# A change to a kernel

A Trainium2 kernel in raw Bass. Each change is traced through the code before it is run; then its result is given, and at the end why.

## The inputs

From the reference program:

~~~python
kernel_name = 'mk_gnn_ffn_d1_gnn_r32_15f210'
~~~

The reference program's inputs, by name, type and shape:

~~~text
x: float32 [256, 768]
src: int32 [8192]
dst: int32 [8192]
L0_gnn_W1: float32 [768, 6144]
L0_gnn_a_src1: float32 [8, 768]
L0_gnn_a_dst1: float32 [8, 768]
L0_gnn_b1: float32 [6144]
L0_gnn_W2: float32 [6144, 768]
L0_gnn_a_src2: float32 [1, 768]
L0_gnn_a_dst2: float32 [1, 768]
L0_gnn_b2: float32 [768]
L0_ffn_attn_q: float32 [4, 768, 768]
L0_ffn_attn_k: float32 [4, 768, 768]
L0_ffn_attn_v: float32 [4, 768, 768]
L0_ffn_attn_o: float32 [4, 768, 768]
L0_ffn_ffn_wi: float32 [4, 768, 96]
L0_ffn_ffn_wo: float32 [4, 96, 768]
L0_ffn_ln1: float32 [4, 768]
L0_ffn_ln2: float32 [4, 768]
L0_ffn_ln_f: float32 [768]
L0_ffn_rel_emb: float32 [32, 12]
L0_ffn_gate_w: float32 [2, 768, 8]
L0_ffn_moe_w1: float32 [2, 8, 768, 96]
L0_ffn_moe_w2: float32 [2, 8, 96, 768]
~~~

## The kernel

This version passes the check below. Parts that the changes do not touch are left out, as marked.

~~~python
from contextlib import ExitStack, contextmanager
import numpy as np
import concourse.bass as bass
from concourse import mybir
F32 = mybir.dt.float32
F32R = mybir.dt.float32r
BF16 = mybir.dt.bfloat16
I32 = mybir.dt.int32
ALU = mybir.AluOpType
ACT = mybir.ActivationFunctionType
AX = mybir.AxisListType.X
P = 128
N = 256
NB = N // P
D = 768
KC = D // P
HALF = D // 2
SLAB = KC * HALF
E = 8192
EC = E // P
GH = 8
L = 4
H = 12
DK = 64
F = 96
NE = 8
NBUCKET = 32
RING = 4
# ... lines 29 to 35 stand in the diff
BIG = 3e38
# ... lines 37 to 44 stand in the diff
        self.eng, self.sem, self.base, self.n = eng, sem, 0, 0
# ... lines 46 to 50 left out
    def loop(self, start, end, per):
        first = self.base + self.n
        with self.eng.Fori(start, end) as it:
            self.base, self.n = it * per + (first - start * per), 0
# ... lines 55 to 61 stand in the diff
            return ctx.enter_context(nc.sbuf_tensor(name, shape, dt))
        def sem(name):
            return ctx.enter_context(nc.semaphore(name))
        raw = sb("raw", [P, RING, SLAB])
        w_hi = sb("w_hi", [P, RING, SLAB], F32R)
        w_lo = sb("w_lo", [P, RING, SLAB], F32R)
        act_hi = sb("act_hi", [P, KC, N], F32R)
        act_lo = sb("act_lo", [P, KC, N], F32R)
# ... lines 70 to 73 left out
        ident = sb("ident", [P, P])
# ... lines 75 to 78 left out
        mv = sb("mv", [P, NB, 2])
# ... lines 80 to 88 stand in the diff
            def gsb(name, shape, dt=F32):
# ... lines 90 to 119 left out
        qT = sb("qT", [P, KC, N])
# ... lines 121 to 132 left out
        gel = qT[:, 0:2, :]
        hidc = qT[:, 2:4, :]
# ... lines 135 to 140 stand in the diff
        tied = sb("tied", [P, NB, NE, NE])
        rank = sb("rank", [P, NB, NE])
        gexp = sb("gexp", [P, NB, NE])
        gden = sb("gden", [P, NB])
        cw = sb("cw", [P, NB, NE])
        bank = [ctx.enter_context(nc.psum_tensor(f"bank{b}", [P, 512], F32)) for b in range(8)]
        dist_dram = nc.dram_tensor("dist_dram", (P, H, REL), F32, kind="Internal").ap()
        x_loaded = sem("x_loaded")
        small_loaded = sem("small_loaded")
        idx_loaded = sem("idx_loaded")
        raw_loaded = [sem(f"raw_loaded{r}") for r in range(RING)]
# ... lines 152 to 155 left out
        pool_const = sem("pool_const")
# ... lines 157 to 163 stand in the diff
        sq_ready = sem("sq_ready")
# ... lines 165 to 167 left out
        rms_row_ready = sem("rms_row_ready")
# ... lines 169 to 209 left out
        o_part = sem("o_part")
# ... lines 211 to 218 stand in the diff
        cw_ready = sem("cw_ready")
# ... lines 220 to 227 left out
        out_part = sem("out_part")
        final_ready = sem("final_ready")
        dve_step = sem("dve_step")
        xv = x.rearrange("(b p) d -> p b d", p=P)
# ... lines 232 to 238 stand in the diff
        def halves(b):
            return bank[b][:, :].rearrange("p (c n) -> p c n", c=2)
        def turned(c):
# ... lines 242 to 247 stand in the diff
        @block.sync
        def _(sp):
            sp.dma_start(res[:, :, :], xv).then_inc(x_loaded, 16)
            sp.dma_start(ident[:, :], ident_in).then_inc(x_loaded, 16)
            for r in range(RING):
# ... lines 253 to 264 stand in the diff
                load_pos(0, pos)
            with sp.Fori(0, L // 2) as it:
                for pos in range(AHEAD, PAIR_SLABS + AHEAD):
                    load_pos(it, pos)
            sp.wait_ge(final_ready, 2)
            sp.dma_start(ov, final[:, :, :]).then_inc(out_stored, 16)
            sp.wait_ge(out_stored, 16)
        @block.gpsimd
        def _(pool):
            pool.dma_start(idx_i[:, 0, :], src.rearrange("(p c) -> p c", p=P)).then_inc(idx_loaded, 16)
            pool.dma_start(idx_i[:, 1, :], dst.rearrange("(p c) -> p c", p=P)).then_inc(idx_loaded, 16)
# ... lines 276 to 279 left out
            def power(n):
                pool.wait_ge(rs_ready, n)
                nc.gpsimd.tensor_tensor(rs_out[:, :], rs_in[:, :], minus_half[:, :], ALU.pow)\
# ... lines 283 to 288 stand in the diff
            pool.dma_start(dist_dram.rearrange("p h r -> h p r"),
                           dist[:, :].unsqueeze(1).to_broadcast([H, P, REL])).then_inc(dist_stored, 16)
# ... lines 291 to 296 stand in the diff
            pool.wait_ge(agg2_full, 4)
            pool.wait_ge(dist_stored, 16)
            skew = bass.AP(tensor=dist_dram.tensor, offset=dist_dram.offset + P - 1,
# ... lines 300 to 310 stand in the diff
            act.dma_start(earlier[:, :, :], earlier_in.partition_broadcast(P)).then_inc(small_loaded, 16)
            def split(k, r, rows=P, n=SLAB, first=False):
                act.wait_ge(raw_loaded[r], 16 * (k + 1))
                if not first:
                    act.wait_ge(slab_used, k * 4 + (r - 3))
                nc.scalar.activation(w_hi[0:rows, r, 0:n], raw[0:rows, r, 0:n], ACT.Copy)\
                    .then_inc(hi_ready, 1)
            def split_pos(it, pos):
                split(it * (PAIR_SLABS // 4) + (GNN_SLABS // 4 + pos // 4), pos % 4, *slab_shape(pos))
# ... lines 320 to 327 left out
            def h_copy(i, g, slab, buf, b):
                half, tok = divmod(g, 2)
                if tok == 0:
                    act.wait_ge(h_part, i * 2 + (half + 1))
                else:
                    act.wait_ge(slab_used, slab + (half + 1))
                nc.scalar.activation(h_nat[:, buf, tok, cols(half)], bank[b][:, 0:HALF], ACT.Copy)\
                    .then_inc(h_ready, 1)
            def row_spread(i):
                act.wait_ge(alpha_ready, i + 1)
                nc.scalar.activation(srcrow[:, :, :],
                                     alpha[:, 0, :].unsqueeze(2).to_broadcast([P, NB, P]),
                                     ACT.Copy).then_inc(row_ready, 1)
# ... lines 341 to 345 left out
            def graph_pT(i):
                act.wait_ge(gpT_full, i + 1)
                nc.scalar.activation(gpT[:, :, :], halves(7), ACT.Copy).then_inc(gpT_ready, 1)
            def elu_bias(i, p):
# ... lines 350 to 352 left out
                for c in range(2):
                    col = i * KC + (2 * p + c)
                    nc.scalar.activation(elu_y[:, p % 2, c, :], halves(6 + p % 2)[:, c, :], ACT.Identity,
                                         bias=b1_sb[:, bass.ds(col, 1)]).then_inc(y_ready, 1)
# ... lines 357 to 373 left out
            def squares(m, g):
                half, tok = divmod(g, 2)
                act.wait_ge(res_ready, (m - 1) * 4 + (g + 1))
# ... lines 377 to 385 stand in the diff
                if row is not None:
                    act.wait_ge(rstd_ready, m + 2)
                    nc.scalar.activation(spread[:, :, :], rs_out[:, :].unsqueeze(2).to_broadcast([P, NB, P]),
                                         ACT.Copy).then_inc(spread_ready, 1)
                    act.wait_ge(row2_full, row)
                    nc.scalar.activation(rms_row[:, :], bank[3][:, 0:N], ACT.Copy).then_inc(rms_row_ready, 1)
# ... lines 392 to 400 left out
            nc.scalar.activation(dist[:, :], bank[0][0:H, 0:REL], ACT.Copy).then_inc(dist_ready, 1)
# ... lines 402 to 407 left out
            for b in range(NB):
                nc.scalar.activation(count[:, b, :], bank[2 + b][:, 0:N], ACT.Copy).then_inc(count_ready, 1)
# ... lines 410 to 447 left out
            def scores_exp(ly, hd):
                b = hd % PB
                act.wait_ge(max_ready, ly * H + (hd + 1))
# ... lines 451 to 454 left out
            def probT_copy(ly, hd):
                act.wait_ge(pT_full, ly * H + (hd + 1))
                if hd >= 2:
                    act.wait_ge(ctx_full, ly * (H // 2) + hd // 2)
                nc.scalar.activation(probT[:, hd % 2], halves(4 + hd % 2), ACT.Copy).then_inc(pT_ready, 1)
            def context_high(ly, j):
                act.wait_ge(ctx_full, ly * (H // 2) + (j + 1))
                nc.scalar.activation(hid_hi[:, j, :], bank[6 + j % 2][:, 0:N], ACT.Copy)\
                    .then_inc(ctx_hi_ready, 1)
            with act.Fori(0, L // 2) as it:
                for par in range(2):
                    ly = it * 2 + par
                    p0 = FIRST_POS[par]
# ... lines 468 to 471 left out
                    for g in range(4):
                        half, tok = divmod(g, 2)
                        if tok == 0:
                            act.wait_ge(v_part, ly * 2 + (half + 1))
                        else:
                            act.wait_ge(slab_used, pair_slab(it, p0 + 4 + half + 1))
                        nc.scalar.activation(v_nat[:, tok, cols(half)], bank[4 + g][:, 0:HALF], ACT.Copy,
# ... lines 479 to 487 stand in the diff
                        probT_copy(ly, hd)
                        if hd + 2 < H:
# ... lines 490 to 492 left out
                    context_high(ly, H // 2 - 1)
# ... lines 494 to 496 left out
                    norm_end(m + 1, ln2(ly), it * 3 + 3 if par == 1 else None)
                    if par == 0:
                        act.wait_ge(slab_used, pair_slab(it, WI_POS[0] + 1))
                        nc.scalar.activation(hid_hi[0:F, KC, :], bank[2][0:F, 0:N], ACT.Relu)\
                            .then_inc(base_hi_ready, 1)
# ... lines 502 to 507 stand in the diff
                    split_pos(it, p0 + 11)
# ... lines 509 to 511 left out
                    for b in range(NB):
                        nc.scalar.activation(cwx[:, b, :].rearrange("p (e f) -> p e f", e=NE),
                                             cw[:, b, :].unsqueeze(2).to_broadcast([P, NE, F]),
                                             ACT.Copy).then_inc(cwx_ready, 1)
# ... lines 516 to 521 left out
                    def expert_high(f):
                        act.wait_ge(weighted_ready, it * KC + (f + 1))
                        nc.scalar.activation(hid_hi[:, f, :], hidc[:, f % 2, :], ACT.Copy)\
                            .then_inc(m_hi_ready, 1)
# ... lines 526 to 537 stand in the diff
            squares(2 * L + 1, 3)
        @block.vector
        def _(dve):
# ... lines 541 to 543 left out
            def split(s, r, rows=P, n=SLAB):
# ... lines 545 to 551 stand in the diff
                for c in range(3 * half, 3 * half + 3):
                    dve.wait_ge(act_hi_ready, m * KC + (3 * half + (3 if c % 3 == 2 else 2)))
                    high = act_hi[:, c, :].bitcast(F32)
                    if weight is None:
                        ins = nc.vector.tensor_tensor(act_lo[:, c, :], turned(c), high, ALU.subtract)
# ... lines 557 to 564 left out
            def layernorm(t, to, n, done):
# ... lines 566 to 574 left out
                for g in range(4):
                    half, b = divmod(g, 2)
                    nc.vector.tensor_scalar(to[:, b, cols(half)], t[:, b, cols(half)], mv[:, b, 0:1],
                                            rs_out[:, b:b + 1], ALU.subtract, ALU.mult).then_inc(done, 1)
# ... lines 579 to 664 left out
            split(3, 3)
            for half in range(2):
                alphas(0, 0, half)
            split(4, 0)
            dve.wait_ge(count_ready, 2)
# ... lines 670 to 676 stand in the diff
            graph_norm(0)
            for half in range(2):
                alphas(1, 1, half)
            split(5, 1)
            with own.loop(0, (GH - 2) // 2, 2 * (2 + 2 + 3)) as it:
                for u in range(2):
                    i = it * 2 + u
                    elu_all(i)
# ... lines 685 to 691 stand in the diff
                    split(i * 4 + 9, 1)
# ... lines 693 to 699 stand in the diff
            for half in range(2):
                alphas(GH, 0, half)
            graph_max(GH)
            split_pos(0, 1)
            graph_norm(GH)
            for g in range(4):
                half, tok = divmod(g, 2)
# ... lines 707 to 715 left out
            def scores_max(ly, hd):
                b = hd % PB
                dve.wait_ge(s_full, ly * H + (hd + 1))
                dve.wait_ge(bias_loaded, 32)
                if hd >= PB:
                    dve.wait_ge(pT_full, ly * H + (hd - PB + 1))
# ... lines 722 to 729 left out
            def scores_norm(ly, hd):
                b = hd % PB
                dve.wait_ge(exp_ready, ly * (2 * H) + (2 * hd + 2))
# ... lines 733 to 737 left out
            def context_low(ly, j):
                dve.wait_ge(ctx_hi_ready, ly * (H // 2) + (j + 1))
# ... lines 740 to 746 stand in the diff
                    t = res[:, tok, cols(half)]
                    if scale:
                        ins = nc.vector.scalar_tensor_tensor(t, bank[g][:, 0:HALF], rs_out[:, tok:tok + 1], t,
                                                             ALU.mult, ALU.add)
# ... lines 751 to 758 stand in the diff
            def gate_weights(it):
                dve.wait_ge(logit_full, it + 1)
                for b in range(NB):
                    ins = nc.vector.tensor_scalar(lg[:, b, :], bank[6][:, b * NE:(b + 1) * NE],
# ... lines 763 to 775 left out
                nc.vector.tensor_tensor(lg[:, :, :], lg[:, :, :],
                                        lmax[:, :].unsqueeze(2).to_broadcast([P, NB, NE]),
                                        ALU.subtract).then_inc(lmax_ready, 1)
# ... lines 779 to 788 left out
            dense = 1 + H + 1
            with own.loop(0, L // 2, 2 * dense + 11) as it:
                for par in range(2):
                    ly = it * 2 + par
# ... lines 793 to 803 stand in the diff
                                dve.wait_ge(slab_used, pair_slab(it, p0 + half + 1))
                            n = 3 * half + c
                            t = qT if n < 6 else kT
# ... lines 807 to 818 stand in the diff
                        scores_norm(ly, hd)
                        if hd + 3 < H:
# ... lines 821 to 823 left out
                    context_low(ly, H // 2 - 1)
                    split_pos(it, p0 + 8)
# ... lines 826 to 833 stand in the diff
                        dve.wait_ge(base_hi_ready, ly + 1)
# ... lines 835 to 841 stand in the diff
                        continue
                    dve.wait_ge(slab_used, pair_slab(it, WI_POS[1] + 1))
                    dve.wait_ge(rms_row_ready, it * 3 + 3)
                    nc.vector.scalar_tensor_tensor(base[0:F, :], bank[2][0:F, 0:N], 0.0, rms_row[0:F, :],
# ... lines 846 to 850 left out
                    def expert_scaled(f):
                        if f % 3 < 2:
                            dve.wait_ge(m_part, it * 4 + (f // 3 * 2 + f % 3 + 1))
                        else:
                            dve.wait_ge(slab_used, pair_slab(it, W1_POS + f // 3 + 1))
# ... lines 856 to 858 left out
                                                ALU.mult).then_inc(scaled_ready, 1)
# ... lines 860 to 866 stand in the diff
                        if f >= 2:
# ... lines 868 to 870 left out
                            .then_inc(weighted_ready, 1)
# ... lines 872 to 889 stand in the diff
                                                        lnf_sb[:, :], ALU.mult, ALU.mult))
# ... lines 891 to 893 left out
        def _(pe):
            def split3(to, a_hi, a_lo, b_hi, b_lo, start, stop):
                nc.tensor.matmul(to, a_hi, b_hi, start=start, stop=False)
                nc.tensor.matmul(to, a_hi, b_lo, start=False, stop=False)
                return nc.tensor.matmul(to, a_lo, b_hi, start=False, stop=stop)
            def part(t, r, c, a, b, width=HALF):
                return t[:, r, c * width + a:c * width + b]
            def by_tokens(g, r, a_hi, a_lo, to, start=True, stop=True, ready=None):
                tok = slice(g % 2 * P, (g % 2 + 1) * P)
# ... lines 903 to 909 left out
            def by_features(to, r, a, b, width=HALF, ready=None, chunks=range(KC)):
                for c in chunks:
                    if ready is not None:
                        ready(c)
                    last = split3(to, part(w_hi, r, c, a, b, width), part(w_lo, r, c, a, b, width),
                                  act_hi[:, c, :], act_lo[:, c, :], c == 0, c == KC - 1)
                return last
            def turn_half(m, half, t):
                for c in range(3 * half, 3 * half + 3):
                    for b in range(NB):
                        last = nc.tensor.transpose(turned(c)[:, b * P:(b + 1) * P],
                                                   t[:, b, c * P:(c + 1) * P], ident[:, :])
                last.then_inc(nxT_full, 1)
# ... lines 923 to 933 stand in the diff
                    last.then_inc(slab_used if tok else h_part, 1)
                    if g == 0 and after_first is not None:
                        after_first()
            def source_row(i, wait_y=True):
                pe.wait_ge(row_ready, i + 1)
                if not (isinstance(i, int) and i == 0) and wait_y:
                    pe.wait_ge(y_ready, i * 6 - 2)
                for b in range(NB):
                    last = nc.tensor.transpose(bank[7][:, b * P:(b + 1) * P], srcrow[:, b, :], ident[:, :])
                last.then_inc(row_full, 1)
            def turn_weights(i):
                pe.wait_ge(gp_ready, i + 1)
                for s in range(NB):
                    for d in range(NB):
                        last = nc.tensor.transpose(halves(7)[:, s, d * P:(d + 1) * P],
                                                   e_sb[:, d, s * P:(s + 1) * P], ident[:, :])
                last.then_inc(gpT_full, 1)
            def aggregate(i, buf):
                pe.wait_ge(gpT_ready, i + 1)
                for p in range(3):
                    if p == 2:
                        pe.wait_ge(y_ready, i * 6 + 2)
                    for c in range(2):
                        for s in range(NB):
                            last = nc.tensor.matmul(halves(6 + p % 2)[:, c, :],
# ... lines 959 to 969 stand in the diff
                    if tok:
                        last.then_inc(slab_used, 1)
                    elif last_head:
                        last.then_inc(h_part, 1)
                    if g == 1 and between is not None:
                        between()
# ... lines 976 to 979 left out
            pe.wait_ge(x_loaded, 32)
# ... lines 981 to 991 stand in the diff
                    for k in range(4):
# ... lines 993 to 996 left out
                    last.then_inc(onehot_used, 1)
# ... lines 998 to 1004 stand in the diff
                nc.tensor.matmul(bank[b][:, 0:HALF], zeros[:, 0:P], zeros[:, 0:HALF], start=True, stop=False)
            turn_weights(0)
            with pe.Fori(0, (GH - 2) // 2) as it:
# ... lines 1008 to 1020 stand in the diff
# ... lines 1021 to 1026 left out
            def scores(ly, j):
                for b in range(2):
                    hd = 2 * j + b
                    rows = slice(b * DK, (b + 1) * DK)
                    if hd >= 4:
                        pe.wait_ge(max_ready, ly * H + (hd - 3))
                    for qb in range(NB):
                        last = nc.tensor.matmul(halves(2 * (j % 2) + b)[:, qb, :],
                                                qT[rows, j, qb * P:(qb + 1) * P], kT[rows, j, :],
                                                start=True, stop=True)
                    last.then_inc(s_full, 1)
            def turn_probs(ly, hd):
                pe.wait_ge(p_ready, ly * H + (hd + 1))
                if hd >= 2:
                    pe.wait_ge(pT_ready, ly * H + (hd - 1))
# ... lines 1042 to 1046 left out
            def context(ly, j):
                if j >= 2:
                    pe.wait_ge(ctx_lo_ready, ly * (H // 2) + (j - 1))
                for b in range(2):
                    hd = 2 * j + b
                    pe.wait_ge(pT_ready, ly * H + (hd + 1))
# ... lines 1053 to 1057 left out
            def row_of_rms(value):
                pe.wait_ge(spread_ready, value)
                for b in range(NB):
                    last = nc.tensor.transpose(bank[3][:, b * P:(b + 1) * P], spread[:, b, :], ident[:, :])
                last.then_inc(row2_full, 1)
            turn_tokens(1, 0)
            with pe.Fori(0, L // 2) as it:
                for par in range(2):
                    ly = it * 2 + par
# ... lines 1067 to 1074 stand in the diff
                    for n in (1, 2):
                        by_features(bank[n][:, 0:N], r, n * P, (n + 1) * P, chunks=early)
                    for n in range(3):
                        last = by_features(bank[n][:, 0:N], r, n * P, (n + 1) * P, chunks=late,
                                           ready=low(m) if n == 0 else None)
                        last.then_inc(slab_used if n == 2 else qk_part, 1)
                        if n == 0:
                            row_of_rms(it * 3 + (par + 1))
# ... lines 1083 to 1089 stand in the diff
                            pe.wait_ge(qk_ready, ly * 12 + (n - 3))
                        last = by_features(bank[n % 4][:, 0:N], (p0 + half) % RING, c * P, (c + 1) * P)
                        last.then_inc(slab_used if c == 2 else qk_part, 1)
# ... lines 1093 to 1099 stand in the diff
                    scores(ly, 0)
# ... lines 1101 to 1155 stand in the diff
                                    for b in range(NB):
                                        last = nc.tensor.transpose(
                                            halves(4 + k // 2)[:, k % 2, b * P:(b + 1) * P],
                                            cwx[:, b, k * P:(k + 1) * P], ident[:, :])
# ... lines 1160 to 1166 stand in the diff
                    for g in range(4):
                        half, tok = divmod(g, 2)
                        ts = slice(tok * P, (tok + 1) * P)
                        to = bank[g][:, 0:HALF]
                        if g == 3:
                            turn_tokens(m + 2, 0)
# ... lines 1173 to 1178 stand in the diff
                        if tok == 0:
                            last.then_inc(out_part, 1)
                        elif par == 1:
                            last.then_inc(slab_used, 1 + half)
                        else:
                            last.then_inc(slab_used if half else out_part, 1)
def kernel(x, src, dst, **w):
# ... lines 1186 to 1190 left out
    def g(name):
        return np.asarray(w[name])
    slabs = np.zeros((SLABS, P, SLAB), np.float32)
    at = 0
    def put(t):
        nonlocal at
        slabs[at:at + len(t), :t.shape[1], :t.shape[2]] = t
        at += len(t)
    W1, W2 = g("L0_gnn_W1"), g("L0_gnn_W2")
    put(columns(W1[:, :D]))
    put(columns(W1[:, D:2 * D]))
    for i in range(GH):
        if i + 2 < GH:
            put(columns(W1[:, (i + 2) * D:(i + 3) * D]))
        put(columns(W2[i * D:(i + 1) * D]))
# ... lines 1206 to 1212 stand in the diff
            put(columns(g("L0_ffn_moe_w2")[m].reshape(NE * F, D)))
        put(g("L0_ffn_ffn_wo")[ly][None])
    far = np.abs(np.arange(-(N - 1), N))
    starts = list(range(1, 8)) + [int(np.ceil(8 * 2 ** (k / 2))) for k in range(8)]
    bucket = sum((far >= s).astype(np.int64) for s in starts) + 16 * (np.arange(-(N - 1), N) > 0)
    buckets = (np.arange(NBUCKET)[:, None] == bucket[None]).astype(np.float32)
    arrays = {
        "x": np.asarray(x), "src": np.asarray(src), "dst": np.asarray(dst), "slabs": slabs,
        "avec": np.stack([g("L0_gnn_a_src1"), g("L0_gnn_a_dst1")], axis=1),
        "a2": np.concatenate([g("L0_gnn_a_src2"), g("L0_gnn_a_dst2")]),
        "b1c": g("L0_gnn_b1").reshape(GH * KC, P).T,
        "b2": g("L0_gnn_b2"),
# ... lines 1225 to 1231 stand in the diff
        "buckets": buckets,
        "earlier": np.tril(np.ones((NE, NE), np.float32), -1),
# ... lines 1234 to 1244 left out
~~~

## The check

Each version is built for the chip and then run in the instruction-level simulator with its race detector on. The run must end, and the outputs must be finite and agree with the reference within bounds. A version can fail by a data race, a semaphore race, a deadlock, NaN or inf, wrong values, a read of memory that it has not written, or a refusal by the build. The simulator fills memory that was never written with NaN and refuses most reads of bytes that still belong to an earlier tile. The race detector takes semaphore waits and drains, with what follows from them, as order. Queue order serves between TensorE's matmuls and transposes, except in the row-tile case below; on another engine it does not order a compute instruction's write after an earlier compute instruction's read, whatever the distance. It also counts as data races, when nothing orders them, two engines on one PSUM bank and 32-partition quadrant, reads included; two matmuls from different row tiles of one tiling mode into one bank and quadrant; and two Pool instructions in which different Q7 cores both read or both write the same 16 partitions, the cores being counted from each operand's start partition. A wait on an engine's compute instruction covers its earlier compute instructions. Most reads of SBUF or PSUM bytes last written under another tensor's name are refused, padding included.

## Change 1, to the kernel above

~~~diff
--- before.py
+++ after.py
@@ -29,7 +29,6 @@
 GNN_SLABS = 4 * GH
 PAIR_SLABS = 24
 SLABS = GNN_SLABS + L // 2 * PAIR_SLABS + 2
-WI_COLS = KC * F
 REL = 2 * N - 1
 BW = REL - P + 1
 MASKED = -1e30
@@ -37,8 +36,10 @@
 FIRST_POS = (0, 10)
 WI_POS = (8, 18)
 WO_POS = (9, 23)
+WI_WIDTH = (F, F + NE)
 W1_POS, W2_POS = 19, 21
 AHEAD = 2
+POOL_SPLITS = ((7, 10, 11), (17, 20, 21, 22, 24, 25))
 PB = 4
 class Chain:
     def __init__(self, eng, sem):
@@ -55,7 +56,7 @@
             yield it
             assert self.n == per, (self.n, per)
         self.base, self.n = first + (end - start) * per, 0
-def build(nc, x, src, dst, slabs, avec, a2, b1c, b2, ln1c, ln2c, lnf, gate, rel, ident_in,
+def build(nc, x, src, dst, slabs, avec, a2, b1c, b2, ln1c, ln2c, lnf, rel, ident_in,
           iota_in, buckets_in, earlier_in, out):
     with ExitStack() as ctx:
         def sb(name, shape, dt=F32):
@@ -80,9 +81,6 @@
         b1_sb = sb("b1_sb", [P, GH * KC])
         ln1_sb = sb("ln1_sb", [P, (L + 1) * KC])
         ln2_sb = sb("ln2_sb", [P, L * KC])
-        gate_sb = sb("gate_sb", [P, L // 2 * KC * NE])
-        gate_hi = sb("gate_hi", [P, KC * NE], F32R)
-        gate_lo = sb("gate_lo", [P, KC * NE], F32R)
         earlier = sb("earlier", [P, NE, NE])
         holds = sb("holds", [P, H + 1])
         with ExitStack() as gctx:
@@ -135,6 +133,7 @@
         base = qT[:, 4, :]
         scaled = kT[:, 0:2, :]
         cwx = v_nat
+        logitT = qT[:, 5, :]
         lg = sb("lg", [P, NB, NE])
         lmax = sb("lmax", [P, NB])
         above = sb("above", [P, NB, NE, NE])
@@ -157,7 +156,7 @@
         rs_ready = sem("rs_ready")
         rstd_ready = sem("rstd_ready")
         hi_ready = sem("hi_ready")
-        lo_ready = sem("lo_ready")
+        lo_ready = [sem(f"lo_ready{r}") for r in range(RING)]
         slab_used = sem("slab_used")
         nx_ready = sem("nx_ready")
         res_ready = sem("res_ready")
@@ -211,8 +210,7 @@
         base_ready = sem("base_ready")
         base_hi_ready = sem("base_hi_ready")
         base_lo_ready = sem("base_lo_ready")
-        gate_hi_ready = sem("gate_hi_ready")
-        gate_lo_ready = sem("gate_lo_ready")
+        logitT_ready = sem("logitT_ready")
         logit_full = sem("logit_full")
         lmax_ready = sem("lmax_ready")
         gexp2_ready = sem("gexp2_ready")
@@ -232,7 +230,7 @@
         ov = out.rearrange("(b p) d -> p b d", p=P)
         def slab_shape(pos):
             if pos in WI_POS:
-                return P, KC * F
+                return P, KC * WI_WIDTH[WI_POS.index(pos)]
             if pos in WO_POS:
                 return F, D
             return P, SLAB
@@ -242,6 +240,8 @@
             return halves(4 + 2 * (c // 3) + c % 3 // 2)[:, c % 3 % 2, :]
         def cols(half):
             return slice(half * HALF, (half + 1) * HALF)
+        def pair_round(it, pos):
+            return it * (PAIR_SLABS // RING) + (GNN_SLABS // RING + pos // RING + 1)
         def pair_slab(it, pos):
             return it * PAIR_SLABS + (GNN_SLABS + pos)
         block = ctx.enter_context(nc.Block())
@@ -253,12 +253,12 @@
                 sp.dma_start(raw[:, r, :], slabs[r]).then_inc(raw_loaded[r], 16)
             with sp.Fori(1, GH) as k:
                 for r in range(RING):
-                    sp.wait_ge(lo_ready, k * 4 + (r - 3))
+                    sp.wait_ge(lo_ready[r], k)
                     sp.dma_start(raw[:, r, :], slabs[k * 4 + r]).then_inc(raw_loaded[r], 16)
             def load_pos(it, pos):
                 rows, n = slab_shape(pos)
                 r = pos % RING
-                sp.wait_ge(lo_ready, pair_slab(it, pos - 3))
+                sp.wait_ge(lo_ready[r], pair_round(it, pos) - 1)
                 sp.dma_start(raw[0:rows, r, 0:n], slabs[pair_slab(it, pos), 0:rows, 0:n])\
                     .then_inc(raw_loaded[r], 16)
             for pos in range(AHEAD):
@@ -283,6 +283,13 @@
                     .then_inc(rstd_ready, 1)
             def head_vectors(i, source):
                 pool.dma_start(av[:, :, :], source.partition_broadcast(P)).then_inc(av_loaded, 16)
+            def split(k, r, hi, rows=P, n=SLAB):
+                pool.wait_ge(hi_ready, hi)
+                nc.gpsimd.tensor_tensor(w_lo[0:rows, r, 0:n], raw[0:rows, r, 0:n],
+                                        w_hi[0:rows, r, 0:n].bitcast(F32), ALU.subtract)\
+                    .then_inc(lo_ready[r], 1)
+            def split_pos(it, pos):
+                split(pair_round(it, pos), pos % RING, pair_slab(it, pos + 1), *slab_shape(pos))
             power(1)
             head_vectors(0, avec[0])
             pool.wait_ge(dist_ready, 1)
@@ -291,6 +298,7 @@
             with pool.Fori(1, GH) as i:
                 pool.wait_ge(alpha_ready, i)
                 head_vectors(i, avec[i])
+                split(i + 1, 3, i * 4 + 4)
             pool.wait_ge(alpha_ready, GH)
             head_vectors(GH, a2)
             power(2)
@@ -300,11 +308,21 @@
                            ap=[[H * REL - 1, P], [REL, H], [1, BW]])
             pool.dma_start(bias[:, :, :], skew).then_inc(bias_loaded, 16)
             pool.dma_start(lnf_sb[:, :], lnf.partition_broadcast(P)).then_inc(bias_loaded, 16)
-            with pool.Fori(0, 2 * L + 1) as n:
-                power(n + 3)
+            power(3)
+            with pool.Fori(0, L // 2) as it:
+                for par in range(2):
+                    for pos in POOL_SPLITS[par][:2]:
+                        split_pos(it, pos)
+                    power(it * 4 + (2 * par + 4))
+                    if par == 0:
+                        power(it * 4 + 5)
+                    for pos in POOL_SPLITS[par][2:]:
+                        split_pos(it, pos)
+                    if par == 1:
+                        power(it * 4 + 7)
         @block.scalar
         def _(act):
-            for t, s_ in ((b1_sb, b1c), (ln1_sb, ln1c), (ln2_sb, ln2c), (gate_sb, gate),
+            for t, s_ in ((b1_sb, b1c), (ln1_sb, ln1c), (ln2_sb, ln2c),
                           (rel_sb, rel), (buckets, buckets_in)):
                 act.dma_start(t[:, :], s_).then_inc(small_loaded, 16)
             act.dma_start(b2_sb[:, :], b2.partition_broadcast(P)).then_inc(small_loaded, 16)
@@ -377,9 +395,10 @@
                 nc.scalar.activation(v_nat[:, tok, cols(half)], res[:, tok, cols(half)], ACT.Square,
                                      accum_out=ssq4[:, tok, half:half + 1]).then_inc(sq_ready, 1)
             def norm_begin(m, weight):
-                for g in range(3):
-                    squares(m, g)
+                squares(m, 0)
+                squares(m, 1)
                 act_high(m, 0, weight)
+                squares(m, 2)
             def norm_end(m, weight, row=None):
                 squares(m, 3)
                 act_high(m, 1, weight)
@@ -479,9 +498,6 @@
                                              scale=rs_out[:, tok:tok + 1]).then_inc(v_ready, 1)
                         if g == 0 or g == 2:
                             split_pos(it, p0 + 6 + half)
-                    if par == 1:
-                        nc.scalar.activation(gate_hi[:, :], gate_sb[:, bass.ds(it * (KC * NE), KC * NE)],
-                                             ACT.Copy).then_inc(gate_hi_ready, 1)
                     scores_exp(ly, 0)
                     scores_exp(ly, 1)
                     for hd in range(H):
@@ -502,6 +518,9 @@
                         split_pos(it, p0 + 11)
                         norm_begin(m + 2, ln1(ly + 1))
                         continue
+                    act.wait_ge(slab_used, pair_slab(it, WI_POS[1] + 1))
+                    nc.scalar.activation(logitT[F:F + NE, :], bank[2][F:F + NE, 0:N], ACT.Copy)\
+                        .then_inc(logitT_ready, 1)
                     act.wait_ge(base_ready, it + 1)
                     nc.scalar.activation(hid_hi[0:F, KC, :], base[0:F, :], ACT.Copy)\
                         .then_inc(base_hi_ready, 1)
@@ -526,12 +545,11 @@
                     expert_gelu(0)
                     expert_gelu(1)
                     split_pos(it, p0 + 12)
+                    split_pos(it, p0 + 13)
                     for f in range(KC):
                         expert_high(f)
                         if f + 2 < KC:
                             expert_gelu(f + 2)
-                        if f == 2:
-                            split_pos(it, p0 + 13)
                     split_pos(it, PAIR_SLABS)
                     split_pos(it, PAIR_SLABS + 1)
                     norm_begin(m + 2, ln1(ly + 1))
@@ -545,7 +563,7 @@
                 dve.wait_ge(hi_ready, s + 1)
                 nc.vector.tensor_tensor(w_lo[0:rows, r, 0:n], raw[0:rows, r, 0:n],
                                         w_hi[0:rows, r, 0:n].bitcast(F32), ALU.subtract)\
-                    .then_inc(lo_ready, 1)
+                    .then_inc(lo_ready[r], 1)
             def split_pos(it, pos):
                 split(pair_slab(it, pos), pos % 4, *slab_shape(pos))
             def act_low(m, half, weight=None):
@@ -670,7 +688,7 @@
             own.link(nc.vector.tensor_scalar(mask[:, :, :], count[:, :, :], 0.0, MASKED, ALU.is_equal,
                                              ALU.mult))
             graph_max(0)
-            dve.wait_ge(small_loaded, 8 * 16)
+            dve.wait_ge(small_loaded, 7 * 16)
             for b in range(NB):
                 ins = nc.vector.tensor_tensor(res[:, b, :], res[:, b, :], b2_sb[:, :], ALU.add)
             own.link(ins)
@@ -685,7 +703,6 @@
                     split(i * 4 + 6, 2)
                     graph_max(i + 1)
                     alphas(i + 2, u, 0)
-                    split(i * 4 + 7, 3)
                     graph_norm(i + 1)
                     split(i * 4 + 8, 0)
                     alphas(i + 2, u, 1)
@@ -693,7 +710,6 @@
             elu_all(GH - 2)
             split(GNN_SLABS - 2, 2)
             graph_max(GH - 1)
-            split(GNN_SLABS - 1, 3)
             graph_norm(GH - 1)
             elu_all(GH - 1)
             split_pos(0, 0)
@@ -740,7 +756,7 @@
                 nc.vector.tensor_tensor(hid_lo[:, j, :], bank[6 + j % 2][:, 0:N],
                                         hid_hi[:, j, :].bitcast(F32), ALU.subtract)\
                     .then_inc(ctx_lo_ready, 1)
-            def add_blocks(m, weight, announced, between=None, scale=False):
+            def add_blocks(m, weight, announced, scale=False):
                 for g, (full, value) in enumerate(announced):
                     half, tok = divmod(g, 2)
                     dve.wait_ge(full, value)
@@ -751,8 +767,6 @@
                     else:
                         ins = nc.vector.tensor_tensor(t, bank[g][:, 0:HALF], t, ALU.add)
                     ins.then_inc(res_ready, 1)
-                    if g == 1 and between is not None:
-                        between()
                     if g == 2:
                         act_low(m, 0, weight)
                 rms_start(m)
@@ -793,11 +807,11 @@
                     p0 = FIRST_POS[par]
                     m = it * 4 + (2 * par + 1)
                     act_low(m, 1, ln1(ly))
+                    dve.wait_ge(rms_row_ready, it * 3 + (par + 1))
                     for half in range(4):
-                        split_pos(it, p0 + 2 + half)
-                        if half == 0:
-                            dve.wait_ge(rms_row_ready, it * 3 + (par + 1))
                         for c in range(3):
+                            if c == 2:
+                                split_pos(it, p0 + 2 + half)
                             if c < 2:
                                 dve.wait_ge(qk_part, ly * 8 + (2 * half + c + 1))
                             else:
@@ -807,12 +821,6 @@
                             nc.vector.tensor_tensor(t[:, n % 6, :], bank[n % 4][:, 0:N], rms_row[:, :],
                                                     ALU.mult).then_inc(qk_ready, 1)
                     split_pos(it, p0 + 6)
-                    split_pos(it, p0 + 7)
-                    if par == 1:
-                        dve.wait_ge(gate_hi_ready, it + 1)
-                        nc.vector.tensor_tensor(gate_lo[:, :], gate_sb[:, bass.ds(it * (KC * NE), KC * NE)],
-                                                gate_hi[:, :].bitcast(F32), ALU.subtract)\
-                            .then_inc(gate_lo_ready, 1)
                     for hd in range(3):
                         scores_max(ly, hd)
                     for hd in range(H):
@@ -826,8 +834,7 @@
                     split_pos(it, p0 + 9)
                     add_blocks(m + 1, ln2(ly),
                                [(o_part, ly * 2 + 1), (slab_used, pair_slab(it, p0 + 7)),
-                                (o_part, ly * 2 + 2), (slab_used, pair_slab(it, p0 + 8))],
-                               lambda: split_pos(it, p0 + 10))
+                                (o_part, ly * 2 + 2), (slab_used, pair_slab(it, p0 + 8))])
                     act_low(m + 1, 1, ln2(ly))
                     dve.wait_ge(rstd_ready, m + 3)
                     if par == 0:
@@ -835,7 +842,6 @@
                         nc.vector.scalar_tensor_tensor(hid_lo[0:F, KC, :], bank[2][0:F, 0:N], 0.0,
                                                        hid_hi[0:F, KC, :].bitcast(F32), ALU.max, ALU.subtract)\
                             .then_inc(base_lo_ready, 1)
-                        split_pos(it, p0 + 11)
                         add_blocks(m + 2, ln1(ly + 1),
                                    [(out_part, it * 5 + 1), (out_part, it * 5 + 2), (out_part, it * 5 + 3),
                                     (slab_used, pair_slab(it, WO_POS[0] + 1))], scale=True)
@@ -860,7 +866,6 @@
                     gate_weights(it)
                     expert_scaled(0)
                     expert_scaled(1)
-                    split_pos(it, p0 + 11)
                     for f in range(KC):
                         dve.wait_ge(cwT_full, it * 3 + (f // 2 + 1))
                         dve.wait_ge(gelu_ready, it * KC + (f + 1))
@@ -872,18 +877,14 @@
                         if f + 2 < KC:
                             expert_scaled(f + 2)
                         if f == 0:
-                            split_pos(it, p0 + 12)
+                            split_pos(it, p0 + 13)
                         dve.wait_ge(m_hi_ready, it * KC + (f + 1))
                         nc.vector.tensor_tensor(hid_lo[:, f, :], hidc[:, f % 2, :],
                                                 hid_hi[:, f, :].bitcast(F32), ALU.subtract)\
                             .then_inc(m_lo_ready, 1)
-                        if f == 2:
-                            split_pos(it, p0 + 13)
-                    split_pos(it, PAIR_SLABS)
                     add_blocks(m + 2, ln1(ly + 1),
                                [(out_part, it * 5 + 4), (slab_used, pair_slab(it, W2_POS + 1)),
-                                (out_part, it * 5 + 5), (slab_used, pair_slab(it, WO_POS[1] + 1))],
-                               lambda: split_pos(it, PAIR_SLABS + 1))
+                                (out_part, it * 5 + 5), (slab_used, pair_slab(it, WO_POS[1] + 1))])
             dve.wait_ge(rstd_ready, 2 * L + 3)
             for b in range(NB):
                 own.link(nc.vector.scalar_tensor_tensor(final[:, b, :], res[:, b, :], rs_out[:, b:b + 1],
@@ -923,11 +924,11 @@
             def turn_tokens(m, half):
                 pe.wait_ge(res_ready, (m - 1) * 4 + (2 * half + 2))
                 turn_half(m, half, res)
-            def features(i, slab, r, after_first=None):
+            def features(i, rnd, r, after_first=None):
                 for g in range(4):
                     half, tok = divmod(g, 2)
                     if tok == 0:
-                        pe.wait_ge(lo_ready, slab + (half + 1))
+                        pe.wait_ge(lo_ready[r + half], rnd)
                     if g >= 2 or not (isinstance(i, int) and i == 0):
                         pe.wait_ge(h_ready, i * 4 + (g - 1))
                     last = by_tokens(g, r + half, act_hi, act_lo, bank[4 + g % 2][:, 0:HALF])
@@ -959,11 +960,11 @@
                                                     h_nat[:, buf, s, (2 * p + c) * P:(2 * p + c + 1) * P],
                                                     gpT[:, s, :], start=s == 0, stop=s == NB - 1)
                     last.then_inc(agg_full, 1)
-            def second_features(i, slab, r, last_head=False, between=None):
+            def second_features(i, rnd, r, last_head=False, between=None):
                 for g in range(4):
                     half, tok = divmod(g, 2)
                     if tok == 0:
-                        pe.wait_ge(lo_ready, slab + (half + 1))
+                        pe.wait_ge(lo_ready[r + half], rnd)
                     ready = (lambda c: pe.wait_ge(hid_lo_ready, i * 3 + (c // 2 + 1))) if g == 0 else None
                     last = by_tokens(g, r + half, hid_hi, hid_lo, bank[g][:, 0:HALF], start=False,
                                      stop=last_head, ready=ready)
@@ -981,11 +982,11 @@
             for half in range(2):
                 pe.wait_ge(nx_ready, 2 * half + 2)
                 turn_half(0, half, h_nat[:, 0])
-            pe.wait_ge(small_loaded, 8 * 16)
+            pe.wait_ge(small_loaded, 7 * 16)
             nc.tensor.matmul(bank[0][0:H, 0:REL], rel_sb[:, :], buckets[:, :], start=True, stop=True)\
                 .then_inc(dist_full, 1)
             pe.wait_ge(act_lo_ready, KC)
-            features(0, 0, 0)
+            features(0, 1, 0)
             with pe.Fori(0, EC // 8) as c:
                 for side in range(2):
                     pe.wait_ge(onehot_ready, c * 2 + (side + 1))
@@ -998,7 +999,7 @@
             for b in range(NB):
                 last = nc.tensor.matmul(bank[2 + b][:, 0:N], zeros[:, 0:P], zeros[:, 0:N], start=False, stop=True)
             last.then_inc(count_full, 1)
-            features(1, 2, 2, after_first=lambda: source_row(0))
+            features(1, 1, 2, after_first=lambda: source_row(0))
             pe.wait_ge(dist_ready, 1)
             pe.wait_ge(count_ready, 2)
             for b in range(4):
@@ -1008,13 +1009,13 @@
                 for u in range(2):
                     i = it * 2 + u
                     aggregate(i, u)
-                    features(i + 2, i * 4 + 4, 0, after_first=lambda: source_row(i + 1))
-                    second_features(i, i * 4 + 6, 2, between=lambda: turn_weights(i + 1))
+                    features(i + 2, i + 2, 0, after_first=lambda: source_row(i + 1))
+                    second_features(i, i + 2, 2, between=lambda: turn_weights(i + 1))
             aggregate(GH - 2, 0)
             source_row(GH - 1)
-            second_features(GH - 2, GNN_SLABS - 4, 0, between=lambda: turn_weights(GH - 1))
+            second_features(GH - 2, GH, 0, between=lambda: turn_weights(GH - 1))
             aggregate(GH - 1, 1)
-            second_features(GH - 1, GNN_SLABS - 2, 2, last_head=True)
+            second_features(GH - 1, GH, 2, last_head=True)
             source_row(GH)
             turn_weights(GH)
             pe.wait_ge(gpT_ready, GH + 1)
@@ -1067,8 +1068,10 @@
                     p0 = FIRST_POS[par]
                     m = it * 4 + (2 * par + 1)
                     early, late = range(0, 3), range(3, KC)
+                    def low_part(pos):
+                        pe.wait_ge(lo_ready[pos % RING], pair_round(it, pos))
                     low = lambda m_: lambda k: pe.wait_ge(act_lo_ready, m_ * KC + (k + 1))
-                    pe.wait_ge(lo_ready, pair_slab(it, p0 + 1))
+                    low_part(p0)
                     r = p0 % RING
                     by_features(bank[0][:, 0:N], r, 0, P, ready=low(m), chunks=early)
                     turn_tokens(m, 1)
@@ -1083,7 +1086,7 @@
                     for n in range(3, 12):
                         half, c = divmod(n, 3)
                         if c == 0:
-                            pe.wait_ge(lo_ready, pair_slab(it, p0 + half + 1))
+                            low_part(p0 + half)
                         if n == 3:
                             pe.wait_ge(rms_row_ready, it * 3 + (par + 1))
                         else:
@@ -1093,7 +1096,7 @@
                     for g in range(4):
                         half, tok = divmod(g, 2)
                         if tok == 0:
-                            pe.wait_ge(lo_ready, pair_slab(it, p0 + 4 + half + 1))
+                            low_part(p0 + 4 + half)
                         last = by_tokens(g, (p0 + 4 + half) % RING, act_hi, act_lo, bank[4 + g][:, 0:HALF])
                         last.then_inc(slab_used if tok else v_part, 1)
                     pe.wait_ge(qk_ready, ly * 12 + 12)
@@ -1101,55 +1104,55 @@
                     scores(ly, 1)
                     pe.wait_ge(v_ready, ly * 4 + 4)
                     for j in range(H // 2):
+                        if j + 2 < H // 2:
+                            scores(ly, j + 2)
                         turn_probs(ly, 2 * j)
                         turn_probs(ly, 2 * j + 1)
-                        if j + 2 < H // 2:
-                            scores(ly, j + 2)
                         context(ly, j)
                     for g in range(4):
                         half, tok = divmod(g, 2)
                         if tok == 0:
-                            pe.wait_ge(lo_ready, pair_slab(it, p0 + 6 + half + 1))
+                            low_part(p0 + 6 + half)
                         if g == 3:
                             turn_tokens(m + 1, 0)
                         ready = (lambda k: pe.wait_ge(ctx_lo_ready, ly * KC + (k + 1))) if g == 0 else None
                         last = by_tokens(g, (p0 + 6 + half) % RING, hid_hi, hid_lo, bank[g][:, 0:HALF],
                                          ready=ready)
                         last.then_inc(slab_used if tok else o_part, 1)
-                    pe.wait_ge(lo_ready, pair_slab(it, WI_POS[par] + 1))
+                    low_part(WI_POS[par])
                     wi = WI_POS[par] % RING
                     pe.wait_ge(res_ready, m * 4 + 3)
-                    by_features(bank[2][0:F, 0:N], wi, 0, F, width=F, ready=low(m + 1), chunks=early)
+                    width = WI_WIDTH[par]
+                    by_features(bank[2][0:width, 0:N], wi, 0, width, width=width, ready=low(m + 1), chunks=early)
                     turn_tokens(m + 1, 1)
                     if par == 1:
-                        pe.wait_ge(lo_ready, pair_slab(it, W1_POS + 1))
+                        low_part(W1_POS)
                         for f in range(2):
                             by_features(bank[f][:, 0:N], W1_POS % RING, f * P, (f + 1) * P, chunks=early)
-                    by_features(bank[2][0:F, 0:N], wi, 0, F, width=F, ready=low(m + 1), chunks=late)\
+                    by_features(bank[2][0:width, 0:N], wi, 0, width, width=width, ready=low(m + 1), chunks=late)\
                         .then_inc(slab_used, 1)
                     if par == 1:
-                        pe.wait_ge(gate_lo_ready, it + 1)
-                        for tok in range(NB):
-                            for c in range(KC):
-                                ts = slice(tok * P, (tok + 1) * P)
-                                gs = slice(c * NE, (c + 1) * NE)
-                                last = split3(bank[6][:, tok * NE:(tok + 1) * NE], act_hi[:, c, ts],
-                                              act_lo[:, c, ts], gate_hi[:, gs], gate_lo[:, gs],
-                                              c == 0, c == KC - 1)
-                        last.then_inc(logit_full, 1)
                         row_of_rms(it * 3 + 3)
                         for f in range(KC):
                             half, c = divmod(f, 3)
+                            if f == 1:
+                                pe.wait_ge(logitT_ready, it + 1)
                             if f == 2:
                                 pe.wait_ge(base_ready, it + 1)
                             if f == 3:
-                                pe.wait_ge(lo_ready, pair_slab(it, W1_POS + 2))
+                                low_part(W1_POS + 1)
                                 pe.wait_ge(rms_row_ready, it * 3 + 3)
                             if f >= 4:
                                 pe.wait_ge(scaled_ready, it * KC + (f - 3))
                             last = by_features(bank[f % 4][:, 0:N], (W1_POS + half) % RING, c * P, (c + 1) * P,
                                                chunks=late if f < 2 else range(KC))
                             last.then_inc(slab_used if c == 2 else m_part, 1)
+                            if f == 1:
+                                for b in range(NB):
+                                    last = nc.tensor.transpose(bank[6][:, b * NE:(b + 1) * NE],
+                                                               logitT[F:F + NE, b * P:(b + 1) * P],
+                                                               ident[F:F + NE, F:F + NE])
+                                last.then_inc(logit_full, 1)
                             if f == 3:
                                 pe.wait_ge(cwx_ready, it * 2 + 2)
                                 for k in range(KC):
@@ -1160,7 +1163,7 @@
                                     if k % 2 == 1:
                                         last.then_inc(cwT_full, 1)
                     pe.wait_ge(base_lo_ready, ly + 1)
-                    pe.wait_ge(lo_ready, pair_slab(it, WO_POS[par] + 1))
+                    low_part(WO_POS[par])
                     if par == 1:
                         pe.wait_ge(scaled_ready, it * KC + KC)
                     wo = WO_POS[par] % RING
@@ -1173,6 +1176,8 @@
                         last = split3(to, hid_hi[0:F, KC, ts], hid_lo[0:F, KC, ts], w_hi[0:F, wo, cols(half)],
                                       w_lo[0:F, wo, cols(half)], True, par == 0)
                         if par == 1:
+                            if tok == 0:
+                                low_part(W2_POS + half)
                             ready = (lambda k: pe.wait_ge(m_lo_ready, it * KC + (k + 1))) if g == 0 else None
                             last = by_tokens(g, (W2_POS + half) % RING, hid_hi, hid_lo, to, start=False,
                                              ready=ready)
@@ -1206,7 +1211,10 @@
     for ly in range(L):
         for name in "qkvo":
             put(columns(g("L0_ffn_attn_" + name)[ly]))
-        put(g("L0_ffn_ffn_wi")[ly].reshape(KC, P, F).transpose(1, 0, 2).reshape(1, P, KC * F))
+        wi = g("L0_ffn_ffn_wi")[ly]
+        if ly % 2:
+            wi = np.concatenate([wi, g("L0_ffn_gate_w")[ly // 2]], axis=1)
+        put(wi.reshape(KC, P, -1).transpose(1, 0, 2).reshape(1, P, -1))
         if ly % 2:
             m = ly // 2
             put(columns(g("L0_ffn_moe_w1")[m].transpose(1, 0, 2).reshape(D, NE * F)))
@@ -1225,7 +1233,6 @@
         "ln1c": np.concatenate([g("L0_ffn_ln1").reshape(-1), g("L0_ffn_ln_f")]).reshape(-1, P).T,
         "ln2c": g("L0_ffn_ln2").reshape(L * KC, P).T,
         "lnf": g("L0_ffn_ln_f"),
-        "gate": g("L0_ffn_gate_w").reshape(L // 2, KC, P, NE).transpose(2, 0, 1, 3).reshape(P, -1),
         "rel": g("L0_ffn_rel_emb"),
         "ident": np.eye(P, dtype=np.float32),
         "iota": np.arange(N, dtype=np.float32),
~~~

### Trace

1. The hunks in order.
- Constants: `WI_COLS` goes; `WI_WIDTH = (96, 104)` and `POOL_SPLITS` come in.
- `gate`, `gate_sb`, `gate_hi`, `gate_lo` and their semaphores go. `logitT = qT[:, 5, :]` and `logitT_ready` come in.
- `lo_ready` becomes four semaphores, one per ring slot; `pair_round` is added, and the SP waits use it.
- Pool gets `split`, seven GNN splits and nine per pair, mixed with `power`.
- ACT: `act_high(m, 0)` moves before `squares(m, 2)`; there is a logit copy; the split of pos 23 is earlier.
- DVE: the matching splits are removed, q/k splits move to `c == 2`, and small waits become 7*16.
- PE: per-slot waits, scores before probability turns, a 104-wide WI product, and logit transposes into bank 6.
- Host: gate columns are appended to odd-layer WI.

2. Does each slab get exactly one low part? DVE keeps pos 2-6, 8, 9, 12-16, 18, 19, 23, which is 15. Pool has 7, 10, 11, 17, 20, 21, 22, 24, 25, which is 9. The sum is 24; pos 24 and 25 are the next pair's 0 and 1, and the first pair's 0 and 1 stay on DVE before the loop. In the GNN, Pool takes slabs 7, 11, ..., 31 (i = 1..7, `hi = i*4+4`), exactly the removed ones; slab 3 stays with DVE.

3. Round counts. Slot r has 8 GNN rounds. Pair 0 pos 0 gives `pair_round` = 0+8+0+1 = 9, and its load waits for 8. Pos 25 in pair 0 gives 15, equal to pair 1 pos 1 (6+8+0+1). GNN PE: `features(i+2, i+2, 0)` uses slabs 4i+4 and 4i+5, round i+2; `second_features(i, i+2, 2)` uses 4i+6 and 4i+7, the same round; slabs 28-31 are round 8 = GH. All agree.

4. Can DVE and Pool increments of one `lo_ready[r]` swap? Increment k+1 needs `hi_ready`, hence `raw_loaded[r]`, hence SP's wait on `lo_ready[r]` at k. They are chained, so no wait is met by the wrong one.

5. Pool's `split` never uses `k` and does not wait on PE. Can it overwrite `w_lo` under a matmul? ACT's split waits `slab_used` at `k*4 + (r-3)`, the end of the slab four earlier, before incrementing `hi_ready`. Pool waits for that increment, so the order follows. The next raw load and the next `w_hi` write follow Pool's `lo_ready`. All Pool split operands start at partition 0 and lie in SBUF, so the Q7 partition shares do not cross.

6. GNN deadlock? Pool now splits slab 4i+3 before fetching head i+1's vectors. For i=1, DVE's `alphas(2, 0, 0)` waits for vectors behind split 7, which waits for ACT's high part of slab 7. The old DVE split 7 stood before `graph_norm(1)`, so that high part could not need `graph_norm(1)`. ACT's exact place is left out, but alphas' half 0 finishes no `alpha_ready` step. For i=2, slab 11 needs slab 7 used, by `second_features(0)`, which needs no head 3 vectors. No cycle appears.

7. Pair-loop order on Pool. After `power(3)`: 7, 10, power 4, power 5, 11, then 17, 20, power 6, 21, 22, 24, 25, power 7. In pair 1 the last power is 11 = 2L+3, which the final DVE wait asks. Could split 10 or 20 block the norm? In the old code DVE split p0+10 came at g=1, before g=2's `res_ready`, while ACT's `norm_begin` needed g=2. So ACT's high part had to precede it, and it does not need power 4 or 6. Split 11 follows power 5; PE needs it only in the next layer at n=3. Splits 24 and 25 need slabs 20 and 21 used; the latter is `last.then_inc(slab_used, 1 + half)` at g=1, before low 22 is needed, and Pool has already done 22. Power 7 comes afterwards in ACT and DVE too. No cycle.

8. ACT's earlier split 23 waits for slab 19 used, that is PE f=2. PE f=2 needs `logitT_ready` and `base_ready`, both earlier than the ACT split. DVE's split 23 at f=0 precedes its `m_hi_ready` wait, and ACT has done the high part before `expert_high(0)`. Closed.

9. Moved q/k splits: half 3, c=2 splits p0+5, whose high part needs slab p0+1 used, ending at n=5. That needs `qk_ready` 2 only. PE n=6 needs split p0+2, done before evacuation of n=2. The ordering holds. The rms-row wait needs only n=0, ACT and Pool's power.

10. Scores before turns. For j=2, heads 8 and 9 need max of heads 4 and 5; max 5 needs `pT_full` of head 1, turned at j=0. For j=3, heads 10 and 11 need max 6 and 7; max 7 needs head 3's turn from j=1. No deadlock. The old `p_ready` wait also covered the exponential of the head whose bank is overwritten. Does `scores_exp` read the bank? Its body is left out. `scores_max` waits `pT_full` of hd-PB, which guards a probability buffer that it writes in rotation of four, and scores wait only on `max_ready`; the printed evidence points to the exponential reading SBUF.

11. WI product: 6*104 = 624 columns per partition fit SLAB 2304. The host's `reshape(KC, P, -1)` puts chunk c at 104c, matching `width=width`. Output is `bank[2][0:104]`. ACT reads partitions 96-103 and DVE 0-95, disjoint quadrants, which the Trainium skill's PSUM page allows at once. PE's f=2 overwrite waits `logitT_ready` at f=1 and `base_ready`.

12. Logit transposes: input partitions 96:104 by 128, identity block `ident[96:104, 96:104]`, output [128, 8]. Start 96 is a legal row tile. Bank 6 held turned chunks 3 and 4; the late WI chunks wait `act_lo_ready`, so both readers are finished. Other bank 6 writers contract over 128 rows, separated by reader waits, and both new transposes share one row tile. `gate_weights` waits `logit_full`; cwT reuses bank 6 only after `cwx_ready`.

13. `logitT` bytes: ACT writes them in qT's own name after WI's `slab_used`, so the scores that read qT[5] are complete. Other aliases use chunks 0-4. The next qT[5] write follows PE through its part semaphores.

14. `small_loaded`: three vectors, rel, buckets, b2 and earlier make 7 DMAs, matching 7*16. `act_high(m, 0)` needs two `res_ready` steps and PE's turn, not g=2; DVE adds g=2 before waiting on it. `low_part(W2_POS + half)` and the WO wait replace the cumulative one.

15. Nothing found fails. The riskiest change is the score write into a bank freed only by `max_ready`, closed by `pe.wait_ge(max_ready, ly * H + (hd - 3))` if the exponential reads SBUF as step 10 infers. The Pool split into `w_lo` is closed by ACT's `slab_used` wait. A pass is forecast, with some doubt for the hidden ACT lines.

Verdict before the run: it passes the check (chance of passing: 82 in 100).

### Result

The version passed the check.

## Why change 1 passed

A near version failed with a data race:

~~~text
RaceCondition: Single-core race (core 0)
READ(w_lo) without proper synchronization with prior op WRITE(w_lo) which is Pool instruction #41, but this READ is only synchronized with Pool instructions through #40.
Prior Instruction I-407 :  PL TensorTensor wait:S[hi_ready]>=R[Pool_tmp_404] out=[dt.float32r@w_lo_set+2304:[[9216, 128], [1, 2304]]] in=[dt.float32@raw_set+2304:[[9216, 128], [1, 2304]], dt.float32@w_hi_set+2304:[[9216, 128], [1, 2304]]] op=AluOpType.subtract  update:S[lo_ready1]++1
[cut]
~~~

From that version to this one:

~~~diff
--- before.py
+++ after.py
@@ -1177,4 +1177,6 @@
                                       w_lo[0:F, wo, cols(half)], True, par == 0)
                         if par == 1:
+                            if tok == 0:
+                                low_part(W2_POS + half)
                             ready = (lambda k: pe.wait_ge(m_lo_ready, it * KC + (k + 1))) if g == 0 else None
                             last = by_tokens(g, (W2_POS + half) % RING, hid_hi, hid_lo, to, start=False,
~~~

The easiest place to break is PE's wait before the expert output product. Previously one `lo_ready` counted every slab, all subtracted on DVE, so the wait for slab 23 (`WO_POS[1] + 1`) also covered slabs 21 and 22. Now DVE splits 23 and Pool splits 21 and 22. `low_part(WO_POS[par])` waits only on `lo_ready[3]`, which proves nothing about Pool's splits of slabs 21 and 22.

The added `low_part(W2_POS + half)` waits on `lo_ready[1]` for slab 21 at g=0 and `lo_ready[2]` for slab 22 at g=2, before `by_tokens` reads `w_lo`.

The near version lacks those two lines. Its message shows a Pool subtract into `w_lo_set+2304`, ring slot 1, updating `lo_ready1`, and a read synchronized only through Pool #40. Position 21 is slot 1. Pool's order is 20, `power(it * 4 + 6)`, 21. PE is ordered behind that power through the rms row, so #40 is likely the power and #41 the slab 21 split. The reading instruction is not printed. The half=1 case alone was not run.

The deciding rule is the checker's as shown by the message: a read on another engine needs a wait that covers the writing instruction. The Trainium skill's overview likewise says engines synchronize only through semaphores. On a chip, PE could read the old low part; not run.

The trace in hindsight. The forecast was right. Step 14 touched the deciding point in one sentence: `low_part(W2_POS + half)` and the WO wait replace the cumulative one. Step 2 had listed slabs 21 and 22 on Pool and 23 on DVE, but step 14 did not use that list. Step 15 ranked the score write and Pool's write into `w_lo` above it, leaving out PE's read of Pool's result.

The counts recompute: 15 + 9 = 24 splits, rounds 9 and 15, last power 11, 624 columns, seven small loads.

Step 6's placing of ACT's high part and `alpha_ready`, and step 10's exponential reading SBUF, rested on left-out lines. The pass settles both doubts for the simulator only: no deadlock and no reported race there.

To carry over. When one cumulative semaphore is split per slot and part of its producing work moves to another engine, list every slab each old wait covered and find a wait on the new producer before each read.
